# A change to a kernel

A Trainium2 kernel in raw Bass. Each change is traced through the code before it is run; then its result is given, and at the end why.

## The inputs

From the reference program:

~~~python
kernel_name = 'mk_seq_postln_d2_jaxref_r8_b3adc5'
~~~

The reference program's inputs, by name, type and shape:

~~~text
L0_attn_x: float32 [4, 1024, 128]
L0_attn_W_in: float32 [512, 128]
L0_attn_conv_w: float32 [256, 1, 4]
L0_attn_conv_b: float32 [256]
L0_attn_W_x: float32 [33, 256]
L0_attn_W_dt: float32 [256, 1]
L0_attn_b_dt: float32 [256]
L0_attn_A_log: float32 [256, 16]
L0_attn_D_param: float32 [256]
L0_attn_W_out: float32 [128, 256]
L0_ffn_gate_w: float32 [16, 128]
L0_ffn_w_gate_up: float32 [16, 128, 128]
L0_ffn_w_down: float32 [16, 64, 128]
L0_ffn_shared_w_gate: float32 [352, 128]
L0_ffn_shared_w_up: float32 [352, 128]
L0_ffn_shared_w_down: float32 [128, 352]
L0_ffn_shared_gate_w: float32 [1, 128]
L1_attn_W_ih: float32 [80, 128]
L1_attn_W_hh: float32 [80, 20]
L1_attn_b_ih: float32 [80]
L1_attn_b_hh: float32 [80]
L1_attn_W_mu: float32 [3, 20]
L1_attn_b_mu: float32 [3]
L1_attn_W_sig: float32 [1, 20]
L1_attn_b_sig: float32 [1]
L1_ffn_router_w: float32 [4, 128, 4]
L1_ffn_router_b: float32 [4, 4]
L1_ffn_ln_g: float32 [4, 4, 128]
L1_ffn_ln_b: float32 [4, 4, 128]
L1_ffn_w1: float32 [4, 4, 128, 512]
L1_ffn_b1: float32 [4, 4, 512]
L1_ffn_w2: float32 [4, 4, 512, 128]
L1_ffn_b2: float32 [4, 4, 128]
~~~

## The kernel

This version passes the check below. Parts that the changes do not touch are left out, as marked.

~~~python
from contextlib import ExitStack
import concourse.bass as bass
from concourse import mybir
F32 = mybir.dt.float32
BF16 = mybir.dt.bfloat16
ALU = mybir.AluOpType
ACT = mybir.ActivationFunctionType
P = 128
B, T, D = 4, 1024, 128
TAPS = 4
DI, S = 256, 16
NB = DI // P
HALF = 512
NH = T // HALF
CH = 128
NCH = T // CH
CT = B * CH
E0, F0, SH = 16, 64, 352
SB = -(-SH // P)
U0 = E0 * F0 // P + SB
PE_ = 20
L, E1, F1 = 4, 4, 512
FB = F1 // P
# ... lines 24 to 29 left out
        def sem(name):
            return ctx.enter_context(nc.semaphore(name))
        body(nc, A, ctx, sem, out)
def body(nc, A, ctx, sem, out):
    def sbuf(name, shape, dt=F32):
        return ctx.enter_context(nc.sbuf_tensor(name, shape, dt))
    def psum(name, shape, dt=F32):
        return ctx.enter_context(nc.psum_tensor(name, shape, dt))
# ... lines 38 to 69 left out
    ones = sbuf("ones", [P, 1])
# ... lines 71 to 76 left out
    w_down = sbuf("w_down", [P, U0, P])
# ... lines 78 to 90 left out
    res0 = sbuf("res0", [P, CT])
    mid_x = sbuf("mid_x", [P, CT])
    x2 = sbuf("x2", [P, CT])
    xtok = sbuf("xtok", [P, NCH, B, D])
    silu = sbuf("silu", [P, CT])
    hid0 = sbuf("hid0", [P, CT])
# ... lines 97 to 104 stand in the diff
    cell_t = sbuf("cell_t", [96, B])
    w_mu = sbuf("w_mu", [PE_ + 2, 4])
    w_mub = sbuf("w_mub", [PE_ + 2, 4, P])
    steps = sbuf("steps", [P, 2, 2, CH])
    icol = sbuf("icol", [P, NCH])
# ... lines 110 to 116 left out
    xl = sbuf("xl", [P, 2, CT])
# ... lines 118 to 121 left out
    part = sbuf("part", [P, CT])
    at_z, at_q, at_w, at_m, at_s = terms, xhat, hid1, comb_b, xl
# ... lines 124 to 147 left out
    mask1 = sbuf("mask1", [P, B, E1])
    comb1 = sbuf("comb1", [P, B, E1])
# ... lines 150 to 162 stand in the diff
            self.centred, self.square = centred, square
            self.var = sbuf(name + "_var", [P, B])
            self.rstd = sbuf(name + "_rstd", [P, B])
            self.src_ready = sem(name + "_src_ready")
# ... lines 167 to 173 left out
            self.out_done = sem(name + "_out_done")
    n0 = Norm("n0", p_gate, p_up, hid0, silu)
# ... lines 176 to 209 left out
    out_done = sem("m_out_done")
    xm_done = sem("m_xm_done")
    loaded = sem("r_loaded")
# ... lines 213 to 245 left out
    in_gates = sem("l_in_gates")
    gates_done = sem("l_gates_done")
    act_done = sem("l_act_done")
    cand_done = sem("l_cand_done")
    keep_done = sem("l_keep_done")
# ... lines 251 to 258 stand in the diff
    esig_done = sem("a_esig_done")
    mu_done = sem("a_mu_done")
    ab_done = sem("a_ab_done")
    z_done = sem("a_z_done")
# ... lines 263 to 272 stand in the diff
    st_done = sem("a_st_done")
    mv_done = sem("a_mv_done")
# ... lines 275 to 290 left out
    g_summed = sem("f1_summed")
    g_y = sem("f1_y")
    g_x = sem("f1_x")
    NL = L + 1
    UN = E1 * FB
    tile = lambda t, j: t[:, j * P:(j + 1) * P]
    flat = lambda t: t.rearrange("p b t -> p (b t)")
    def norm_pe(nm, n, src, ready, extra=None, early=None):
        pe = nc.tensor
        if early is None:
            pe.wait_ge(*ready)
            nc.tensor.matmul(nm.misc[:, :], mean_w[:, :], src, start=True, stop=True).then_inc(nm.mean_done, 1)
# ... lines 303 to 353 left out
    def choose_dve(n, E, W, bank, bias, logit, left, top, mid, arg, half, mask, comb, tanh_, share_of, s_logit, s_step, s_arg, s_tanh, s_comb):
# ... lines 355 to 359 left out
        else:
            nc.vector.tensor_tensor(logit[:, :, 0:E], found, bias, ALU.add).then_inc(s_step, 1)
# ... lines 362 to 368 left out
        nc.vector.tensor_tensor(mid[:, :, :], top[:, :, 0:1], top[:, :, 1:2], ALU.add).then_inc(s_step, 1)
        dve.wait_ge(s_step, n * 6 + 3)
        nc.vector.scalar_tensor_tensor(out=arg[:, :, :], in0=mid[:, :, :].to_broadcast([P, B, E]), scalar=-0.5,
                                       in1=logit[:, :, 0:E], op0=ALU.mult, op1=ALU.add).then_inc(s_arg, 1)
# ... lines 373 to 385 left out
        nc.vector.tensor_tensor(comb[:, :, :], mask[:, :, :], half[:, :, :], ALU.mult).then_inc(s_comb, 1)
    def choose_act(n, arg, tanh_, s_arg, s_tanh):
        nc.scalar.wait_ge(s_arg, n + 1)
        nc.scalar.activation(tanh_[:, :, :], arg[:, :, :], ACT.Tanh).then_inc(s_tanh, 1)
    def layer0_pe(q):
        pe = nc.tensor
        if not isinstance(q, int) or q:
            pe.wait_ge(n0.out_done, 2 * q)
            pe.wait_ge(xt_ready, q)
# ... lines 395 to 401 stand in the diff
        mm.then_inc(logit_done, 1)
        yield
        nc.tensor.matmul(p_gate[:, :], w_share[:, :].to_broadcast([P, P]), mid_x[:, :], start=True, stop=True)\
            .then_inc(share_done, 1)
        for _ in range(3):
# ... lines 407 to 414 left out
        for u in range(U0):
# ... lines 416 to 418 left out
            nc.tensor.matmul(p_gate[:, :], w_gate[:, u, :], mid_x[:, :], start=True, stop=True).then_inc(gate_done, 1)
# ... lines 420 to 422 left out
            nc.tensor.matmul(p_up[:, :], w_up[:, u, :], mid_x[:, :], start=True, stop=True).then_inc(up_done, 1)
# ... lines 424 to 434 stand in the diff
        pe.wait_ge(n0.out_done, 2 * q + 2)
# ... lines 436 to 441 stand in the diff
        yield from norm_act(n0, 2 * q)
        yield
        act.wait_ge(share_done, q + 1)
        nc.scalar.activation(share[:, :], p_gate[:, :], ACT.Tanh, scale=0.5).then_inc(share_tanh, 1)
# ... lines 446 to 454 left out
        for u in range(U0):
# ... lines 456 to 459 left out
            nc.scalar.activation(silu[:, :], p_gate[:, :], ACT.Tanh, scale=0.5).then_inc(silu_done, 1)
# ... lines 461 to 468 left out
    def layer0_dve(q):
# ... lines 470 to 476 left out
        nc.vector.tensor_scalar(share[:, :], share[:, :], 0.25, 0.25, ALU.mult, ALU.add).then_inc(share_ready, 1)
        yield
        def weigh(u):
# ... lines 480 to 489 left out
            nc.vector.tensor_tensor(hid0w[:, u % 2, :], hid0[:, :], weight, ALU.mult).then_inc(hidw_done, 1)
        for u in range(U0):
# ... lines 492 to 498 left out
            nc.vector.scalar_tensor_tensor(out=hid0[:, :], in0=silu[:, :], scalar=1.0, in1=p_gate[:, :],
                                           op0=ALU.add, op1=ALU.mult).then_inc(act0_done, 1)
# ... lines 501 to 503 left out
            nc.vector.tensor_tensor(hid0[:, :], hid0[:, :], p_up[:, :], ALU.mult).then_inc(hid_done, 1)
            yield
        weigh(U0 - 1)
# ... lines 507 to 513 stand in the diff
    att_slots = lambda q: 17 + q + 1
    past = lambda q: q * (q + 1) // 2
# ... lines 516 to 522 stand in the diff
        pe.wait_ge(mz_taken, min(q + 4, NCH) * NB)
        pe.wait_ge(xm_done, min(q + 3, NCH))
# ... lines 525 to 536 stand in the diff
                weights = at_w[:, i % 2, :]
            else:
                pe.wait_ge(wm_done, q + 1)
                weights = at_m[:, 0, :]
            for j in range(B):
# ... lines 542 to 553 stand in the diff
            mm = nc.tensor.transpose(tile(p_misc1, j), ntok[:, j, :], ident[:, :])
        mm.then_inc(x3t_done, 1)
        yield
        def mean_of_two(n):
            pe.wait_ge(g_summed, n * E1 - 1)
            nc.tensor.matmul(p_misc1[:, :], mean_w[:, :], part[:, :], start=True, stop=False, skip_group_check=True)
            pe.wait_ge(g_weighted, n * E1)
            nc.tensor.matmul(p_misc1[:, :], mean_w[:, :], terms[:, (E1 - 1) % 2, :], start=False, stop=True,
                             skip_group_check=True).then_inc(n1.mean_done, 1)
        for l in range(L):
            n = q * L + l
            src = x3[:, :] if l == 0 else xl[:, l % 2, :]
# ... lines 566 to 579 left out
            pe.wait_ge(n1.out_done, q * NL + l + 1)
            for v in range(UN + 2):
                if v < UN:
                    if v >= 2:
                        pe.wait_ge(g_gelu, n * UN + v - 1)
                    if v == 1:
                        pe.wait_ge(g_combT_taken, n + 1)
                    if v % FB == 0:
                        pe.wait_ge(w1_loaded[v // FB], 16 * (n + 1))
                    nc.tensor.matmul(p_hid[:, v % 2, :], w1[:, v // FB, (v % FB) * P:(v % FB + 1) * P], xhat[:, :],
                                     start=True, stop=True).then_inc(g_h, 1)
                if v >= 2:
                    w = v - 2
                    e, f = w // FB, w % FB
                    pe.wait_ge(g_gelu, n * UN + w + 1)
# ... lines 595 to 598 left out
                    nc.tensor.matmul((p_misc1, p_acc1)[e % 2][:, :], w2[:, e, f, :], hid1[:, w % 2, :],
                                     start=(f == 0), stop=(f == FB - 1)).then_inc(g_y, 1)
                yield
        yield from norm_pe(n1, q * NL + L, xl[:, L % 2, :], (n1.src_ready, (q + 1) * NL), None, lambda: mean_of_two((q + 1) * L))
    def layer1_act(q):
        act = nc.scalar
        for _ in range(3):
            yield
        act.wait_ge(mup_done, q * 4 + 4)
        nc.scalar.activation(esig[:, :], p_hid[:, 1, :], ACT.Exp, scale=-1.0).then_inc(esig_done, 1)
        for _ in range(4):
            yield
        for i in range(q + 1):
            act.wait_ge(z_done, past(q) + i + 1)
            if i:
                act.wait_ge(w_done, past(q) + i)
# ... lines 615 to 625 stand in the diff
        yield
        for l in range(L):
            n = q * L + l
            ln = norm_act(n1, q * NL + l)
            for s_ in range(5):
                next(ln)
                if s_ == 2:
                    choose_act(n, arg1, tanh1, g_arg, g_tanh)
                if s_ == 4:
# ... lines 635 to 637 left out
                    nc.scalar.copy(combT1[:, :], p_hid[0:E1, 1, :]).then_inc(g_combT_taken, 1)
                    act.preload_act_table(ACT.Gelu)
                yield
            for v in range(UN + 2):
                if v < UN:
                    act.wait_ge(g_h, n * UN + v + 1)
                    if v >= 2:
# ... lines 645 to 650 stand in the diff
        dve = nc.vector
        dve.wait_ge(mup_done, q * 4 + 1)
        nc.vector.tensor_scalar(mw[:, 0, :], p_hid[:, 0, :], 0.0, None, ALU.max).then_inc(mup_taken, 1)
        yield
        dve.wait_ge(mup_done, q * 4 + 2)
        nc.vector.tensor_scalar(mw[:, 1, :], p_hid[:, 1, :], 0.0, 1.0 / T, ALU.max, ALU.mult).then_inc(mup_taken, 1)
        yield
        dve.wait_ge(mup_done, q * 4 + 3)
        dve.wait_ge(steps_loaded[q % 2], 16 * (q // 2 + 1))
        nc.vector.scalar_tensor_tensor(out=mdrive[:, :].rearrange("p (b t) -> p b t", b=B),
                                       in0=p_hid[:, 0, :].rearrange("p (b t) -> p b t", b=B), scalar=0.0,
                                       in1=steps[:, q % 2, 0:1, :].to_broadcast([P, B, CH]),
                                       op0=ALU.max, op1=ALU.mult).then_inc(mup_taken, 1)
# ... lines 664 to 666 left out
        nc.vector.tensor_tensor(mdrive[:, :], mdrive[:, :], mw[:, 1, :], ALU.add).then_inc(m_step, 1)
# ... lines 668 to 674 left out
        nc.vector.tensor_scalar(mw[:, 1, :], esig[:, :], 1.0, 0.5 ** 0.5, ALU.add, ALU.mult).then_inc(m_step, 1)
        yield
        dve.wait_ge(m_step, q * 3 + 2)
        nc.vector.tensor_tensor(at_a[:, :].rearrange("p (b t) -> p b t", b=B), mw[:, 1, :].rearrange("p (b t) -> p b t", b=B),
                                steps[:, q % 2, 1:2, :].to_broadcast([P, B, CH]), ALU.mult).then_inc(m_step, 1)
        dve.wait_ge(mu_done, q + 1)
        nc.vector.tensor_tensor(at_b[:, :].rearrange("p (b t) -> p b t", b=B), mu[:, :, 1:CH + 1],
                                mw[:, 1, :].rearrange("p (b t) -> p b t", b=B), ALU.mult).then_inc(ab_done, 1)
# ... lines 683 to 685 left out
        for i in range(q + 3):
            if i <= q:
                if i >= 2:
                    dve.wait_ge(q_done, past(q) + i - 1)
                nc.vector.scalar_tensor_tensor(out=at_z[:, i % 2, :], in0=at_a[:, :], scalar=icol[:, i:i + 1],
                                               in1=at_b[:, :], op0=ALU.mult, op1=ALU.subtract).then_inc(z_done, 1)
            if i == q + 2:
                dve.wait_ge(w_done, past(q + 1))
                nc.vector.tensor_tensor(at_m[:, 0, :].rearrange("p (b t) -> p b t", b=B),
                                        at_w[:, q % 2, :].rearrange("p (b t) -> p b t", b=B),
                                        causal[:, :].rearrange("p (o t) -> p o t", o=1).to_broadcast([P, B, CH]),
                                        ALU.mult).then_inc(wm_done, 1)
# ... lines 698 to 704 stand in the diff
        dve.wait_ge(rn_done, q + 1)
        dve.wait_ge(xt_ready, q + 1)
        for j in range(B):
            mm = nc.vector.scalar_tensor_tensor(out=rtok[:, j, :], in0=tile(p_acc1, j), scalar=rnorm[:, j:j + 1],
                                                in1=xtok[:, bass.ds(q, 1), j, :].rearrange("p o d -> p (o d)"),
                                                op0=ALU.mult, op1=ALU.add)
# ... lines 711 to 722 left out
        nc.vector.tensor_scalar(vtok[:, :], mv[:, :, 1:2].rearrange("p b o -> p (b o)"), EPS, None, ALU.add).then_inc(vt_done, 1)
# ... lines 724 to 732 left out
        for l in range(L):
            n = q * L + l
            src = x3[:, :] if l == 0 else xl[:, l % 2, :]
# ... lines 736 to 742 left out
            def weigh(e):
                m = n * E1 + e
                dve.wait_ge(g_y, n * UN + (e + 1) * FB)
                dve.wait_ge(g_rows_loaded[e // 2], 16 * (n + 1))
                nc.vector.scalar_tensor_tensor(out=terms[:, e % 2, :], in0=(p_misc1, p_acc1)[e % 2][:, :],
                                               scalar=b2[:, l * E1 + e:l * E1 + e + 1], in1=comb_b[:, e, :],
                                               op0=ALU.add, op1=ALU.mult).then_inc(g_weighted, 1)
            def add(e):
                m = n * E1 + e
                dve.wait_ge(g_weighted, m + 1)
# ... lines 753 to 759 stand in the diff
            for v in range(UN + 2):
                if v in (6, 10, 14):
                    weigh((v - 6) // FB)
                if v in (8, 12, 16):
                    add((v - 8) // FB)
# ... lines 765 to 774 stand in the diff
        yield from norm_dve(n1, q * NL + L, xl[:, L % 2, :], (n1.src_ready, (q + 1) * NL), result[:, :])
    def layer1_pool(q):
        pool = nc.gpsimd
# ... lines 778 to 798 stand in the diff
        pool.wait_ge(ss_done, q + 1)
# ... lines 800 to 805 left out
        for _ in range(4):
            yield
        for l in range(L + 1):
            yield from norm_pool(n1, q * NL + l)
            for _ in range(LAYER - 5):
                yield
    def layer0_pool(q):
        yield
        yield from norm_pool(n0, 2 * q)
        for _ in range(6 + 3 * U0):
            yield
# ... lines 817 to 835 stand in the diff
        act = nc.scalar
# ... lines 837 to 845 stand in the diff
            yield
    def lstm_dve(i):
# ... lines 848 to 854 stand in the diff
            dve.wait_ge(cand_done, n + 1)
            nc.vector.scalar_tensor_tensor(out=add_c[32:32 + PE_, :], in0=gate(0), scalar=1.0,
                                           in1=cand[0:PE_, :], op0=ALU.add, op1=ALU.mult).then_inc(keep_done, 1)
            dve.wait_ge(keep_done, 2 * n + 2)
# ... lines 859 to 873 stand in the diff
        x = lambda k: xin[:, u % 2, :, k:k + CH]
        def taps(j, ks):
            for k in ks:
                mm = nc.tensor.matmul(p_hid[:, 1 - j, :].rearrange("p (b t) -> p b t", b=B), w_tap[:, j, k, :], x(k),
# ... lines 878 to 882 left out
        if u > 3:
            pe.wait_ge(g_gelu, (u - 3) * L * UN)
# ... lines 885 to 900 left out
        if u > 3:
            pe.wait_ge(n1.out_done, (u - 3) * NL)
# ... lines 903 to 919 left out
    def mamba_pre_act(u):
# ... lines 921 to 941 left out
        nc.scalar.copy(ssm[:, :], p_hid[0:2 * S + 1, 1, :]).then_inc(ssm_taken, 1)
        act.wait_ge(mz_done, u * NB + 2)
        nc.scalar.activation(zs[:, 1, :], p_misc1[:, :], ACT.Silu).then_inc(mz_taken, 1)
# ... lines 945 to 952 left out
        for _ in range(8):
# ... lines 954 to 967 left out
            .then_inc(rows_loaded[n % ROWS], 16)
# ... lines 969 to 992 stand in the diff
        for j in range(NB):
            dve.wait_ge(soft_exp, u * NB + j + 1)
            nc.vector.tensor_scalar(t_inc[:, j, :], t_abs[:, j, :], 1.0, None, ALU.add).then_inc(soft_inc, 1)
# ... lines 996 to 1029 stand in the diff
            pool.wait_ge(carried, u * NS)
        nc.gpsimd.tensor_tensor(kc[:, :, :, :].rearrange("p j s b -> p (j s b)"), kc[:, :, :, :].rearrange("p j s b -> p (j s b)"),
                                carry[:, :, :, :].rearrange("p j s b -> p (j s b)"), ALU.mult).then_inc(kc_done, 1)
# ... lines 1033 to 1035 left out
    def put_drive(u, k):
# ... lines 1037 to 1043 left out
        nc.gpsimd.tensor_tensor(flat(drive[:, n % 2, :, :]), du[:, j, :], rows[:, (u * S + s_) % ROWS, 0, :], ALU.mult).then_inc(driven, 1)
        pool.wait_ge(driven, n + 1)
        pool.wait_ge(kc_done, u + 1)
        first = drive[:, n % 2, :, 0:1].rearrange("p b o -> p (b o)")
        nc.gpsimd.tensor_tensor(first, first, kc[:, j, s_, :], ALU.add).then_inc(drive_done, 1)
    def mamba_scan_pool(u, early):
        pool = nc.gpsimd
        for k in range(NS):
# ... lines 1052 to 1055 left out
            if not early:
# ... lines 1057 to 1061 left out
                nc.gpsimd.tensor_tensor(y[:, j, :], y[:, j, :], weighed[:, n % 2, :], ALU.add).then_inc(y_summed, 1)
            yield
    def mamba_scan_pe(u, early):
        pe = nc.tensor
        for k in range(NS):
# ... lines 1067 to 1073 left out
            if early:
                pe.wait_ge(weighed_done, n + 1)
                nc.tensor.matmul(p_hid[:, j, :], ident[:, :], weighed[:, n % 2, :], start=False, stop=(k >= NS - NB),
                                 skip_group_check=True).then_inc(y_summed, 1)
# ... lines 1078 to 1132 left out
        for _ in range(3):
# ... lines 1134 to 1182 left out
        for _ in range(12):
# ... lines 1184 to 1194 left out
        for _ in range(12):
# ... lines 1196 to 1216 left out
        for _ in range(12):
# ... lines 1218 to 1227 left out
        for _ in range(12):
# ... lines 1229 to 1245 left out
        for _ in range(12):
            yield
    def layer1_sp(q):
        sp = nc.sync
        for _ in range(att_slots(q)):
# ... lines 1251 to 1254 left out
        for l in range(L):
            n = q * L + l
            for v in range(LAYER):
# ... lines 1258 to 1269 left out
                if w >= 6 and (w - 6) % FB == 0 and e < E1 and n + 1 < NCH * L:
                    sp.wait_ge(g_h, n * UN + (e + 1) * FB)
                    load_w1(n + 1, e)
                    sp.wait_ge(g_y, n * UN + (e + 1) * FB)
                    load_w2(n + 1, e)
                yield
            if n + 1 < NCH * L:
                sp.wait_ge(g_y, (n + 1) * UN)
                load_w1(n + 1, E1 - 1)
                load_w2(n + 1, E1 - 1)
        for _ in range(5):
            yield
        sp.wait_ge(n1.out_done, (q + 1) * NL)
        sp.dma_start(out[:, :, q * CH:(q + 1) * CH], result[:, :].rearrange("p (b t) -> p b t", b=B)).then_inc(stored, 16)
    def nothing(n):
        for _ in range(n):
            yield
# ... lines 1287 to 1293 stand in the diff
        layer0 = of["layer0"](i + 1) if i + 1 < NCH and "layer0" in of else None
# ... lines 1295 to 1311 stand in the diff
                done[what] += 1
        total = max(CH if i < NCH else 0, ends)
        tail = ends - 5
        while slot < total or (u < NCH and done["leave"] <= LEAVE) or (u + 1 < NCH and done["pre"] <= PRE) \
                or (i == 0 and done["fold"] <= fold_slots):
# ... lines 1317 to 1333 stand in the diff
                            next(burst, None)
                    elif done["scan"] % 2 == 0:
                        next(burst, None)
                    if done["scan"] <= SCAN:
# ... lines 1338 to 1345 stand in the diff
                        next(scan, None)
                        done["scan"] += 1
# ... lines 1348 to 1359 stand in the diff
            burst = of["decays"](u) if "decays" in of else nothing(NS)
            yield from get("soft", u, SOFT)
            scan = get("scan", u, SCAN, True)
            for k in range(SCAN):
                if k == 0:
                    for _ in range(6):
# ... lines 1366 to 1373 left out
        for _ in get("pre", 0, PRE):
            pass
        for _ in unit(0):
            pass
        second = unit(1)
        layer0 = of["layer0"](0) if "layer0" in of else nothing(0)
        live = [second, layer0]
        while live:
            live = [g for g in live if next(g, live) is not live]
    def whole(of):
# ... lines 1384 to 1391 stand in the diff
            for dst, name in ((w_in[:, :], "w_inT"), (conv_b[:, :], "conv_bT"), (w_x[:, :, :], "w_xT"), (w_dt[2 * S:2 * S + 1, :], "w_dtT"),
                              (b_dt[:, :], "b_dtT"), (a_neg[:, :, :], "a_logT"), (d_par[:, :], "d_parT"), (ident[:, :], "c_ident"),
# ... lines 1394 to 1396 left out
                         A["conv_wT"].rearrange("(o j) k c -> o (j k c)", o=1).to_broadcast([P, NB * TAPS * P])).then_inc(m_loaded, 16)
            sp.dma_start(xin[:, 0, :, PAD:], A["xT"][:, :, 0:CH]).then_inc(xin_loaded[0], 16)
# ... lines 1399 to 1406 stand in the diff
                sp.dma_start(dst, A[name]).then_inc(loaded_w, 16)
            sp.wait_ge(loaded_w, 4 * 16)
# ... lines 1409 to 1417 left out
            sp.wait_ge(stored, NCH * 16)
        @block.gpsimd
        def _(pool):
            nc.gpsimd.memset(mean_w[:, :], 1.0 / D).then_inc(prep_p, 1)
            nc.gpsimd.memset(ones[:, :], 1.0).then_inc(prep_p, 1)
            nc.gpsimd.memset(minus_half[:, :], -0.5).then_inc(prep_p, 1)
            nc.gpsimd.memset(logit0[:, :, E0:], -NEVER).then_inc(prep_p, 1)
# ... lines 1425 to 1431 stand in the diff
            nc.gpsimd.memset(decay[:, :, :, 0:1], 0.0).then_inc(prep_p, 1)
# ... lines 1433 to 1435 left out
            whole(dict(soft=mamba_soft_pool, scan=mamba_scan_pool, layer0=layer0_pool, layer1=layer1_pool))
        @block.tensor
# ... lines 1438 to 1444 stand in the diff
            whole(dict(of, start=start))
        @block.scalar
        def _(act):
            act.wait_ge(prep_p, 12)
            act.wait_ge(m_loaded, 10 * 16)
            nc.scalar.activation(a_neg[:, :, :], a_neg[:, :, :], ACT.Exp).then_inc(m_prep, 1)
            whole(dict(pre=mamba_pre_act, soft=mamba_soft_act, scan=mamba_scan_act, leave=mamba_leave_act, decays=decays,
                       layer0=layer0_act, layer1=layer1_act, lstm=lstm_act))
        @block.vector
        def _(dve):
            dve.wait_ge(prep_p, 12)
            dve.wait_ge(m_loaded, 10 * 16)
            for j in range(NB):
                for k in range(TAPS):
                    at = (j * TAPS + k) * P
                    nc.vector.tensor_tensor(w_tap[:, j, k, :], w_in[:, j * P:(j + 1) * P], y[:, at // CT, at % CT:at % CT + P],
                                            ALU.mult).then_inc(m_prep, 1)
# ... lines 1462 to 1475 stand in the diff
def kernel(**a):
    import numpy as np
# ... lines 1478 to 1480 left out
    a = {k: np.asarray(v) for k, v in a.items()}
# ... lines 1482 to 1499 left out
    w_ih, w_hh = a["L1_attn_W_ih"], a["L1_attn_W_hh"]
    b_ih, b_hh = a["L1_attn_b_ih"], a["L1_attn_b_hh"]
    wide_ih, wide_hh = np.zeros((D, P), np.float32), np.zeros((PE_ + 2, P), np.float32)
    for at, g in ((0, 0), (32, 1), (64, 3), (96, 2)):
# ... lines 1504 to 1512 left out
    arrays.update({
# ... lines 1514 to 1522 left out
        "w2T": a["L1_ffn_w2"].reshape(L * E1, FB, P, D).transpose(0, 2, 1, 3),
        "w_router1T": a["L1_ffn_router_w"].transpose(1, 0, 2).reshape(D, L * E1),
        "b_router1T": a["L1_ffn_router_b"],
        "ln_gT": a["L1_ffn_ln_g"].reshape(L * E1, D).T,
# ... lines 1527 to 1534 stand in the diff
        "c_steps": np.stack([(j + 1) / T, 1 / (j + 1)]).astype(np.float32).reshape(2, NCH, CH).transpose(1, 0, 2),
# ... lines 1536 to 1538 left out
    for name, v in arrays.items():
        v = np.ascontiguousarray(v)
# ... lines 1541 to 1546 left out
~~~

## The check

Each version is built for the chip and then run in the instruction-level simulator with its race detector on. The run must end, and the outputs must be finite and agree with the reference within bounds. A version can fail by a data race, a semaphore race, a deadlock, NaN or inf, wrong values, a read of memory that it has not written, or a refusal by the build. The simulator fills memory that was never written with NaN and refuses most reads of bytes that still belong to an earlier tile.

## Change 1, to the kernel above

~~~diff
--- before.py
+++ after.py
@@ -97,8 +97,7 @@
     hid0w = sbuf("hid0w", [P, 2, CT])
     w_ih = sbuf("w_ih", [P, P])
     w_hh = sbuf("w_hh", [PE_ + 2, P])
-    hist = sbuf("hist", [PE_ + 2, B, CH + 1])
-    hprev = sbuf("hprev", [PE_ + 2, B, CH])
+    hist = sbuf("hist", [PE_ + 2, 2, B, CH])
     cand = sbuf("cand", [32, B])
     add_c = sbuf("add_c", [64, B])
     cell = sbuf("cell", [64, B])
@@ -150,13 +149,14 @@
     combT1 = sbuf("combT1", [E1, CT])
     x3 = sbuf("x3", [P, CT])
     result = sbuf("result", [P, CT])
-    p_gates = psum("p_gates", [P, B, CH])
+    p_turn = [psum(f"p_turn{k}", [P, CT]) for k in range(2)]
     p_hid = psum("p_hid", [P, 2, CT])
     p_acc1 = psum("p_acc1", [P, CT])
     p_misc1 = psum("p_misc1", [P, CT])
     p_gate = psum("p_gate", [P, CT])
     p_up = psum("p_up", [P, CT])
-    p_acc0 = psum("p_acc0", [P, CT])
+    gate_bank = lambda i: p_turn[i % 2].rearrange("p (b t) -> p b t", b=B)
+    acc0_bank = lambda q: p_turn[q % 2]
     class Norm:
         def __init__(self, name, misc, small, centred, square):
             self.misc, self.small = misc, small
@@ -251,8 +251,7 @@
     cell_done = sem("l_cell_done")
     cell_tanh = sem("l_cell_tanh")
     h_done = sem("l_h_done")
-    h_saved = sem("l_h_saved")
-    h_carried = sem("l_h_carried")
+    h_ready = sem("l_h_ready")
     mup_done = sem("a_mup_done")
     mup_taken = sem("a_mup_taken")
     m_step = sem("a_m_step")
@@ -263,10 +262,9 @@
     q_done = sem("a_q_done")
     w_done = sem("a_w_done")
     wm_done = sem("a_wm_done")
-    ws_done = sem("a_ws_done")
     ctx_part = sem("a_ctx_part")
     sq_done = sem("a_sq_done")
-    ss_summed = sem("a_ss_summed")
+    ss_part = sem("a_ss_part")
     ss_done = sem("a_ss_done")
     rn_done = sem("a_rn_done")
     rt_done = sem("a_rt_done")
@@ -395,7 +393,7 @@
         yield
         yield from norm_pe(n0, 2 * q, xm[:, :], (xm_done, q + 1))
         if isinstance(q, int) and q == 0:
-            pe.wait_ge(loaded, 12 * 16)
+            pe.wait_ge(loaded, 11 * 16)
         pe.wait_ge(n0.out_done, 2 * q + 1)
         for j in range(B):
             mm = nc.tensor.matmul(p_up[:, j * E0:(j + 1) * E0], tile(mid_x, j), w_router0[:, :], start=True, stop=True)
@@ -424,11 +422,13 @@
             yield
             if u:
                 pe.wait_ge(hidw_done, n)
-                nc.tensor.matmul(p_acc0[:, :], w_down[:, u - 1, :], hid0w[:, (u - 1) % 2, :],
+                if u == 1 and q > 1:
+                    pe.wait_ge(h_done, (q - 1) * CH)
+                nc.tensor.matmul(acc0_bank(q)[:, :], w_down[:, u - 1, :], hid0w[:, (u - 1) % 2, :],
                                  start=(u == 1), stop=False).then_inc(down_done, 1)
             yield
         pe.wait_ge(hidw_done, (q + 1) * U0)
-        nc.tensor.matmul(p_acc0[:, :], w_down[:, U0 - 1, :], hid0w[:, (U0 - 1) % 2, :],
+        nc.tensor.matmul(acc0_bank(q)[:, :], w_down[:, U0 - 1, :], hid0w[:, (U0 - 1) % 2, :],
                          start=False, stop=True).then_inc(down_done, 1)
         yield
         yield from norm_pe(n0, 2 * q + 1, res0[:, :], (n0.src_ready, q + 1))
@@ -436,6 +436,12 @@
         for j in range(B):
             mm = nc.tensor.transpose(p_up[:, j * P:(j + 1) * P], tile(x2, j), ident[:, :])
         mm.then_inc(xt_done, 1)
+        yield
+        if q == 0:
+            pe.wait_ge(loaded, 11 * 16)
+        pe.wait_ge(n0.src_ready, q + 1)
+        nc.tensor.matmul(gate_bank(q), w_ih[:, :], x2[:, :].rearrange("p (b t) -> p b t", b=B),
+                         start=True, stop=False, skip_group_check=True).then_inc(in_gates, 1)
     def layer0_act(q):
         act = nc.scalar
         yield
@@ -507,7 +513,7 @@
         dve.wait_ge(down_done, (q + 1) * U0)
         if not isinstance(q, int) or q:
             dve.wait_ge(in_gates, q)
-        nc.vector.tensor_tensor(res0[:, :], mid_x[:, :], p_acc0[:, :], ALU.add).then_inc(n0.src_ready, 1)
+        nc.vector.tensor_tensor(res0[:, :], mid_x[:, :], acc0_bank(q)[:, :], ALU.add).then_inc(n0.src_ready, 1)
         yield
         yield from norm_dve(n0, 2 * q + 1, res0[:, :], (n0.src_ready, q + 1), x2[:, :])
     LAYER = UN + 7
@@ -516,7 +522,7 @@
     FOLD = 19 + 3 * U0
     def layer1_pe(q):
         pe = nc.tensor
-        pe.wait_ge(h_saved, q + 1)
+        pe.wait_ge(h_done, (q + 1) * CH)
         if not isinstance(q, int) or q:
             pe.wait_ge(n1.out_done, q * NL)
         pe.wait_ge(dt_taken, min(q + 4, NCH) * NB)
@@ -525,12 +531,18 @@
         for g in range(4):
             if g >= 2:
                 pe.wait_ge(mup_taken, q * 4 + (g - 1))
-            nc.tensor.matmul(p_hid[:, g % 2, :], w_mub[:, g, :], hprev[:, :, :], start=True, stop=True).then_inc(mup_done, 1)
+            nc.tensor.matmul(p_hid[:, g % 2, :], w_mub[:, g, :], hist[:, q % 2, :, :], start=True, stop=True).then_inc(mup_done, 1)
             yield
         for _ in range(6):
             yield
         pe.wait_ge(xt_ready, q + 1)
         pe.wait_ge(esig_done, q + 1)
+        def squares(i):
+            pe.wait_ge(sq_done, past(q) + i + 1)
+            for j in range(B):
+                mm = nc.tensor.matmul(p_misc1[:, j:j + 1], tile(at_s[:, i % 2, :], j), ones[:, :],
+                                      start=(i == 0 and j == 0), stop=False, skip_group_check=True)
+            mm.then_inc(ss_part, 1)
         for i in range(q + 1):
             if i < q:
                 pe.wait_ge(w_done, past(q) + i + 1)
@@ -542,12 +554,12 @@
                 mm = nc.tensor.matmul(tile(p_acc1, j), tile(weights, j), xtok[:, i, j, :],
                                  start=(i == 0 and j == 0), stop=False, skip_group_check=True)
             mm.then_inc(ctx_part, 1)
-            yield
-        pe.wait_ge(ws_done, past(q + 1))
-        for j in range(B):
-            mm = nc.tensor.matmul(p_misc1[:, j:j + 1], tile(at_s[:, 1, :], j), ones[:, :], start=True, stop=True)
-        mm.then_inc(ss_summed, 1)
-        for _ in range(6):
+            if i:
+                squares(i - 1)
+            yield
+        squares(q)
+        yield
+        for _ in range(5):
             yield
         pe.wait_ge(nt_done, q + 1)
         for j in range(B):
@@ -615,11 +627,19 @@
             nc.scalar.activation(at_q[:, :], at_z[:, i % 2, :], ACT.Square).then_inc(q_done, 1)
             if i >= 2:
                 act.wait_ge(ctx_part, past(q) + i - 1)
-                act.wait_ge(sq_done, past(q) + i - 1)
             act.wait_ge(q_done, past(q) + i + 1)
             nc.scalar.activation(at_w[:, i % 2, :], at_q[:, :], ACT.Exp, scale=-1.0).then_inc(w_done, 1)
-            yield
-        for _ in range(9):
+            if i < q:
+                if i >= 2:
+                    act.wait_ge(ss_part, past(q) + i - 1)
+                nc.scalar.activation(at_s[:, i % 2, :], at_q[:, :], ACT.Exp, scale=-2.0).then_inc(sq_done, 1)
+            yield
+        yield
+        act.wait_ge(wm_done, q + 1)
+        if q >= 2:
+            act.wait_ge(ss_part, past(q) + q - 1)
+        nc.scalar.activation(at_s[:, q % 2, :], at_m[:, 0, :], ACT.Square).then_inc(sq_done, 1)
+        for _ in range(8):
             yield
         act.wait_ge(x3t_done, q + 1)
         nc.scalar.copy(x3[:, :], p_misc1[:, :]).then_inc(n1.src_ready, 1)
@@ -645,6 +665,8 @@
                         act.wait_ge(g_y, n * UN + v - 1)
                     nc.scalar.activation(hid1[:, v % 2, :], p_hid[:, v % 2, :], ACT.Gelu,
                                          bias=b1f[:, l * UN + v:l * UN + v + 1]).then_inc(g_gelu, 1)
+                    if v == UN - 1 and l < L - 1 and q + 3 < NCH:
+                        act.preload_act_table(ACT.Exp)
                 yield
         yield from norm_act(n1, q * NL + L)
     def layer1_dve(q):
@@ -698,7 +720,7 @@
             yield
         yield
         yield
-        dve.wait_ge(ss_summed, q + 1)
+        dve.wait_ge(ss_part, past(q + 1))
         nc.vector.tensor_scalar(ss[:, :], p_misc1[:, 0:B], 1e-24, None, ALU.max).then_inc(ss_done, 1)
         yield
         yield
@@ -753,7 +775,10 @@
                 if e:
                     dve.wait_ge(g_summed, m)
                 done = e == E1 - 1
-                nc.vector.tensor_tensor(xl[:, (l + 1) % 2, :] if done else part[:, :], part[:, :] if e else src,
+                first = part[:, :] if l == L - 1 else src
+                if e == 0 and l == L - 1:
+                    dve.wait_ge(g_x, q + 1)
+                nc.vector.tensor_tensor(xl[:, (l + 1) % 2, :] if done else part[:, :], part[:, :] if e else first,
                                         terms[:, e % 2, :], ALU.add).then_inc(n1.src_ready if done else g_summed, 1)
                 if done:
                     dve.sem_inc(g_summed, 1)
@@ -765,10 +790,8 @@
                 if v == UN + 1:
                     weigh(E1 - 1)
                     add(E1 - 1)
-                if l == L - 1 and v == 2 * FB + 3:
-                    dve.wait_ge(g_summed, n * E1 + 1)
-                    nc.vector.tensor_tensor(part[:, :], part[:, :], x3[:, :], ALU.add).then_inc(g_x, 1)
-                    dve.wait_ge(g_x, q + 1)
+                if l == L - 1 and v == 4:
+                    nc.vector.tensor_tensor(part[:, :], src, x3[:, :], ALU.add).then_inc(g_x, 1)
                 yield
         if not isinstance(q, int) or q:
             dve.wait_ge(stored, q * 16)
@@ -778,21 +801,6 @@
         for _ in range(8):
             yield
         for i in range(q + 1):
-            if i < q:
-                pool.wait_ge(w_done, past(q) + i + 1)
-                weights = at_w[:, i % 2, :]
-            else:
-                pool.wait_ge(wm_done, q + 1)
-                weights = at_m[:, 0, :]
-            square, total = at_s[:, 0, :], at_s[:, 1, :]
-            if i:
-                pool.wait_ge(ws_done, past(q) + i)
-            nc.gpsimd.tensor_tensor(square if i else total, weights, weights, ALU.mult).then_inc(sq_done, 1)
-            pool.wait_ge(sq_done, past(q) + i + 1)
-            if i:
-                nc.gpsimd.tensor_tensor(total, total, square, ALU.add).then_inc(ws_done, 1)
-            else:
-                pool.sem_inc(ws_done, 1)
             yield
         yield
         yield
@@ -817,19 +825,12 @@
         yield from norm_pool(n0, 2 * q + 1)
     def lstm_pe(i):
         pe = nc.tensor
-        pe.wait_ge(n0.out_done, 2 * i + 2)
-        if not isinstance(i, int) or i:
-            pe.wait_ge(h_carried, i + 2)
-            pe.wait_ge(cand_done, i * CH)
-            pe.wait_ge(act_done, i * CH)
-        else:
-            pe.wait_ge(h_carried, 2)
-        nc.tensor.matmul(p_gates[:, :, :], w_ih[:, :], x2[:, :].rearrange("p (b t) -> p b t", b=B),
-                         start=True, stop=False, skip_group_check=True).then_inc(in_gates, 1)
+        pe.wait_ge(h_ready, 2)
         for t in range(CH):
-            if t:
+            if i or t:
                 pe.wait_ge(h_done, i * CH + t)
-            nc.tensor.matmul(p_gates[:, :, t:t + 1], w_hh[:, :], hist[:, :, t:t + 1],
+            before = hist[:, i % 2, :, t - 1:t] if t else hist[:, 1 - i % 2, :, CH - 1:CH]
+            nc.tensor.matmul(gate_bank(i)[:, :, t:t + 1], w_hh[:, :], before,
                              start=False, stop=False, skip_group_check=True).then_inc(gates_done, 1)
             yield
     def lstm_act(i):
@@ -837,9 +838,9 @@
         for t in range(CH):
             n = i * CH + t
             act.wait_ge(gates_done, n + 1)
-            gates = p_gates[0:96, :, t:t + 1].rearrange("p b o -> p (b o)")
+            gates = gate_bank(i)[0:96, :, t:t + 1].rearrange("p b o -> p (b o)")
             nc.scalar.activation(gates, gates, ACT.Tanh, scale=0.5).then_inc(act_done, 1)
-            nc.scalar.activation(cand[:, :], p_gates[96:128, :, t:t + 1].rearrange("p b o -> p (b o)"), ACT.Tanh)\
+            nc.scalar.activation(cand[:, :], gate_bank(i)[96:128, :, t:t + 1].rearrange("p b o -> p (b o)"), ACT.Tanh)\
                 .then_inc(cand_done, 1)
             act.wait_ge(cell_done, n + 1)
             nc.scalar.activation(cell_t[64:64 + PE_, :], cell[32:32 + PE_, :], ACT.Tanh, scale=0.5).then_inc(cell_tanh, 1)
@@ -848,7 +849,7 @@
         dve = nc.vector
         for t in range(CH):
             n = i * CH + t
-            gate = lambda at: p_gates[at:at + PE_, :, t:t + 1].rearrange("p b o -> p (b o)")
+            gate = lambda at: gate_bank(i)[at:at + PE_, :, t:t + 1].rearrange("p b o -> p (b o)")
             dve.wait_ge(act_done, n + 1)
             nc.vector.scalar_tensor_tensor(out=gate(32), in0=gate(32), scalar=1.0,
                                            in1=cell[32:32 + PE_, :], op0=ALU.add, op1=ALU.mult).then_inc(keep_done, 1)
@@ -859,15 +860,12 @@
             nc.vector.scalar_tensor_tensor(out=cell[32:32 + PE_, :], in0=gate(32), scalar=0.5,
                                            in1=add_c[32:32 + PE_, :], op0=ALU.mult, op1=ALU.add).then_inc(cell_done, 1)
             dve.wait_ge(cell_tanh, n + 1)
-            nc.vector.scalar_tensor_tensor(out=hist[0:PE_, :, t + 1:t + 2], in0=p_gates[64:64 + PE_, :, t:t + 1],
+            if t == 0 and i > 1:
+                dve.wait_ge(mup_done, 4 * (i - 1))
+            nc.vector.scalar_tensor_tensor(out=hist[0:PE_, i % 2, :, t:t + 1], in0=gate_bank(i)[64:64 + PE_, :, t:t + 1],
                                            scalar=1.0, in1=cell_t[64:64 + PE_, :].rearrange("p (b o) -> p b o", o=1),
                                            op0=ALU.add, op1=ALU.mult).then_inc(h_done, 1)
             yield
-        dve.wait_ge(h_done, (i + 1) * CH)
-        if not isinstance(i, int) or i:
-            dve.wait_ge(mup_done, 4 * i)
-        nc.vector.tensor_copy(hprev[0:PE_, :, :], hist[0:PE_, :, 1:CH + 1]).then_inc(h_saved, 1)
-        nc.vector.tensor_copy(hist[0:PE_, :, 0:1], hist[0:PE_, :, CH:CH + 1]).then_inc(h_carried, 1)
     PRE = 11
     def mamba_pre_pe(u):
         pe = nc.tensor
@@ -969,24 +967,25 @@
     def rows_ready(eng, u, s_):
         n = u * S + s_
         eng.wait_ge(rows_loaded[n % ROWS], 16 * (n // ROWS + 1))
-    SOFT = 9
+    SOFT = 13
     def mamba_soft_act(u):
         act = nc.scalar
         for j in range(NB):
             act.wait_ge(dt_abs, u * NB + j + 1)
             nc.scalar.activation(t_abs[:, j, :], t_abs[:, j, :], ACT.Exp, scale=-1.0).then_inc(soft_exp, 1)
+            yield
         yield
         yield
         for j in range(NB):
             act.wait_ge(soft_step, u * NB + j + 1)
             nc.scalar.activation(t_abs[:, j, :], t_abs[:, j, :], ACT.Ln, bias=1.0).then_inc(soft_ln, 1)
-        yield
-        for _ in range(4):
+        act.preload_act_table(ACT.Exp)
+        for _ in range(6):
             yield
         act.wait_ge(kc_arg, (u + 1) * NB)
         nc.scalar.activation(kc[:, :, :, :], kc[:, :, :, :], ACT.Exp).then_inc(kc_exp, 1)
-        yield
-        yield
+        for _ in range(3):
+            yield
     def mamba_soft_dve(u):
         dve = nc.vector
         yield
@@ -996,34 +995,36 @@
             dve.wait_ge(soft_inc, u * NB + j + 1)
             nc.vector.scalar_tensor_tensor(out=t_inc[:, j, :], in0=t_inc[:, j, :], scalar=-1.0, in1=t_abs[:, j, :],
                                            op0=ALU.add, op1=ALU.subtract).then_inc(soft_step, 1)
+            yield
         yield
         yield
         yield
         for j in range(NB):
             dve.wait_ge(soft_fixed, u * NB + j + 1)
             nc.vector.tensor_tensor(flat(delta[:, j, :, :]), flat(delta[:, j, :, :]), t_abs[:, j, :], ALU.add).then_inc(delta_done, 1)
+            yield
             dve.wait_ge(delta_done, u * NB + j + 1)
             nc.vector.tensor_tensor(du[:, j, :], flat(delta[:, j, :, :]), xd[:, j, :], ALU.mult).then_inc(du_done, 1)
             yield
-        yield
-        yield
-        yield
+        for _ in range(3):
+            yield
     def mamba_soft_pool(u):
         pool = nc.gpsimd
-        for _ in range(3):
+        for _ in range(5):
             yield
         for j in range(NB):
             pool.wait_ge(soft_ln, u * NB + j + 1)
             nc.gpsimd.tensor_tensor(t_abs[:, j, :], t_abs[:, j, :], t_inc[:, j, :], ALU.subtract).then_inc(soft_fixed, 1)
-        yield
-        yield
-        yield
+            yield
         for j in range(NB):
             pool.wait_ge(delta_done, u * NB + j + 1)
             nc.gpsimd.tensor_tensor(kc[:, j, :, :], a_neg[:, j, :].rearrange("p (s o) -> p s o", o=1).to_broadcast([P, S, B]),
                                     delta[:, j, :, 0:1].rearrange("p b o -> p o b").to_broadcast([P, S, B]),
                                     ALU.mult).then_inc(kc_arg, 1)
             nc.gpsimd.tensor_scalar(y[:, j, :], xd[:, j, :], d_par[:, j:j + 1], None, ALU.mult).then_inc(y_begun, 1)
+            yield
+            if j == 0:
+                yield
         yield
         pool.wait_ge(kc_exp, u + 1)
         if u:
@@ -1287,7 +1288,8 @@
     SCAN, LEAVE = 2 * NS, 3
     EARLY = 2
     PREP = NB * TAPS + 2
-    def period(i, of):
+    L0_AT = 4
+    def period(i, of, soft):
         lstm = of.get("lstm")
         lstm = lstm(i) if lstm and 0 <= i < NCH else nothing(CH if 0 <= i < NCH else 0)
         layer1 = of["layer1"](i - 1) if i >= 1 else None
@@ -1295,17 +1297,18 @@
         fold = of["fold"]() if i == 0 and "fold" in of else None
         u = i + 2
         early = False
-        get = lambda what, n, *a: of[what](u, *a) if what in of else nothing(n)
-        soft = scan = leave = None
+        get = lambda what, n, u, *a: of[what](u, *a) if what in of else nothing(n)
+        scan = leave = pre = soft_next = None
         if u < NCH:
-            soft, scan, leave = get("soft", SOFT), get("scan", SCAN, early), get("leave", LEAVE, early)
-        pre = (of["pre"](u + 1) if "pre" in of else nothing(PRE)) if u + 1 < NCH else None
+            scan, leave = get("scan", SCAN, u, early), get("leave", LEAVE, u, early)
+        if u + 1 < NCH:
+            pre, soft_next = get("pre", PRE, u + 1), get("soft", SOFT, u + 1)
         burst = of["decays"](u) if u < NCH and "decays" in of else nothing(NS)
-        ends = att_slots(i - 1) + L * LAYER + 5 if layer1 else 0
-        done = dict(soft=0, scan=0, leave=0, fold=0, pre=0)
+        att = att_slots(i - 1) if layer1 else 0
+        ends = att + L * LAYER + 5 if layer1 else 0
+        done = dict(scan=0, leave=0, fold=0, pre=0, soft=0)
         fold_slots = 3 * L * E1 + 12 + 1
         slot = 0
-        more = True
         def advance(g, what, n):
             if done[what] <= n:
                 next(g, None)
@@ -1317,17 +1320,18 @@
             next(lstm, None)
             if layer1:
                 next(layer1, None)
-            att = att_slots(i - 1) if layer1 else 0
             o = (slot - att) % LAYER
             heavy = layer1 is not None and slot >= att and 6 <= o < LAYER - 1 and slot < tail
-            if layer0 and (layer1 is None or slot * 15 % 32 < 15 or slot >= CH):
+            if layer0 and not (heavy and slot < CH) and slot >= (L0_AT if layer1 else 0):
                 next(layer0, None)
             if i == 0:
                 advance(fold, "fold", fold_slots) if fold else done.__setitem__("fold", done["fold"] + 1)
+            if u + 1 < NCH and done["pre"] > PRE:
+                advance(soft_next, "soft", SOFT)
             if u < NCH:
-                if done["soft"] <= SOFT:
-                    if layer1 is None or slot >= 6:
-                        advance(soft, "soft", SOFT)
+                if soft[1] <= SOFT:
+                    next(soft[0], None)
+                    soft[1] += 1
                 elif layer1 is None:
                     if done["scan"] == 0:
                         for _ in range(6):
@@ -1338,8 +1342,8 @@
                         advance(scan, "scan", SCAN)
                 elif heavy:
                     advance(scan, "scan", SCAN)
-                if layer1 and att - 2 <= slot < tail - 2:
-                    for _ in range({21: 1, 22: 1, 0: 1, 1: 2, 2: 1, 3: 1, 4: 1}.get(o, 0)):
+                if layer1 and att - 1 <= slot < tail - 2:
+                    for _ in range({22: 1, 0: 2, 1: 2, 2: 2, 3: 1}.get(o, 0)):
                         next(burst, None)
                 if slot >= tail and (done["scan"] > SCAN or (layer1 and done["scan"] >= SCAN)) and done["leave"] <= LEAVE:
                     if done["scan"] == SCAN:
@@ -1348,12 +1352,11 @@
                     advance(leave, "leave", LEAVE)
             if u + 1 < NCH and (slot >= tail if i else done["leave"] > LEAVE - 1 and done["fold"] > fold_slots):
                 advance(pre, "pre", PRE)
-            if slot == CH - 1:
-                next(lstm, None)
             slot += 1
         for g in (layer1, layer0):
             for _ in g or ():
                 pass
+        return [soft_next, done["soft"]]
     def opening(of):
         get = lambda what, u, n, *a: of[what](u, *a) if what in of else nothing(n)
         def unit(u):
@@ -1384,8 +1387,9 @@
         opening(of)
         if "start" in of:
             of["start"]()
+        soft = [of["soft"](2) if "soft" in of else nothing(SOFT), 0]
         for i in range(NCH + 1):
-            period(i, of)
+            soft = period(i, of, soft)
     with nc.Block() as block:
         @block.sync
         def _(sp):
@@ -1399,8 +1403,7 @@
             load_x(1)
             for dst, name in ((w_router0[:, :], "w_router0T"), (w_share[:, :], "w_shareT"),
                               (w_gate[:, :, :], "w_gateT"), (w_up[:, :, :], "w_upT"), (w_down[:, :, :], "w_downT"),
-                              (w_ih[:, :], "w_ihT"), (w_hh[:, :], "w_hhT"), (hist[PE_:PE_ + 2, :, :], "c_ones"),
-                              (hprev[PE_:PE_ + 2, :, :], "c_ones2"),
+                              (w_ih[:, :], "w_ihT"), (w_hh[:, :], "w_hhT"), (hist[PE_:PE_ + 2, :, :, :], "c_ones"),
                               (w_mu[:, :], "w_muT"), (icol[:, :], "c_icol"), (causal[:, :], "c_causal")):
                 sp.dma_start(dst, A[name]).then_inc(loaded, 16)
             for dst, name in ((ln_g[:, :], "ln_gT"), (ln_b[:, :], "ln_bT"), (b1[:, :], "b1T"), (b2[:, :], "b2T")):
@@ -1425,7 +1428,7 @@
             nc.gpsimd.memset(logit1[:, :, 4:8], NEVER).then_inc(prep_p, 1)
             nc.gpsimd.memset(logit1[:, :, 8:16], -NEVER).then_inc(prep_p, 1)
             nc.gpsimd.memset(cell[:, :], 0.0).then_inc(prep_p, 1)
-            nc.gpsimd.memset(hist[0:PE_, :, 0:1], 0.0).then_inc(h_carried, 1)
+            nc.gpsimd.memset(hist[0:PE_, 1, :, CH - 1:CH], 0.0).then_inc(h_ready, 1)
             nc.gpsimd.memset(mu[:, :, CH:CH + 1], 0.0).then_inc(prep_p, 1)
             nc.gpsimd.memset(xin[:, 0, :, 0:PAD], 0.0).then_inc(prep_p, 1)
             nc.gpsimd.memset(w_dt[0:2 * S, :], 0.0).then_inc(prep_p, 1)
@@ -1438,7 +1441,7 @@
         def _(pe):
             pe.wait_ge(prep_p, 12)
             def start():
-                pe.wait_ge(loaded, 12 * 16)
+                pe.wait_ge(loaded, 11 * 16)
                 pe.wait_ge(loaded_w, 9 * 16)
                 pe.wait_ge(prep_v, 3)
             of = dict(pre=mamba_pre_pe, scan=mamba_scan_pe, leave=mamba_leave_pe, fold=fold_pe, layer0=layer0_pe, layer1=layer1_pe, lstm=lstm_pe)
@@ -1462,14 +1465,14 @@
             dve.wait_ge(m_prep, 1 + NB * TAPS)
             nc.vector.tensor_scalar(a_neg[:, :, :], a_neg[:, :, :], -1.0, None, ALU.mult).then_inc(m_prep, 1)
             def start():
-                dve.wait_ge(loaded, 12 * 16)
+                dve.wait_ge(loaded, 11 * 16)
                 dve.wait_ge(loaded_w, 9 * 16)
                 nc.vector.tensor_scalar(w_hh[0:PE_, :], w_hh[0:PE_, :], 0.5, None, ALU.mult).then_inc(prep_v, 1)
                 nc.vector.tensor_scalar(w_mu[0:PE_, :], w_mu[0:PE_, :], 0.5, None, ALU.mult).then_inc(prep_v, 1)
                 dve.wait_ge(prep_v, 2)
                 nc.vector.tensor_copy(w_mub[:, :, :], w_mu[:, :].rearrange("p (n o) -> p n o", o=1).to_broadcast([PE_ + 2, 4, P]))\
                     .then_inc(prep_v, 1)
-                dve.sem_inc(h_carried, 1)
+                dve.sem_inc(h_ready, 1)
             of = dict(soft=mamba_soft_dve, scan=mamba_scan_dve, leave=mamba_leave_dve, fold=fold_dve, layer0=layer0_dve,
                       layer1=layer1_dve, lstm=lstm_dve)
             whole(dict(of, start=start))
@@ -1527,8 +1530,7 @@
         "ln_bT": a["L1_ffn_ln_b"].reshape(L * E1, D).T,
         "b1T": a["L1_ffn_b1"].reshape(L * E1 * FB, P).T,
         "b2T": a["L1_ffn_b2"].reshape(L * E1, D).T,
-        "c_ones": np.ones((2, B, CH + 1), np.float32),
-        "c_ones2": np.ones((2, B, CH), np.float32),
+        "c_ones": np.ones((2, 2, B, CH), np.float32),
         "c_icol": (np.arange(P)[:, None] + P * np.arange(NCH)[None]).astype(np.float32),
         "c_causal": (np.arange(CH)[None] >= np.arange(P)[:, None])
         .astype(_mybir.dt.np(BF16)),
~~~

### Trace

1. Hunks in diff order, no judgement.
   - `hist` becomes [22, 2, B, CH]; `hprev` goes.
   - `p_gates` and `p_acc0` become `p_turn[0..1]`, selected by `gate_bank(i)` and `acc0_bank(q)`.
   - `h_saved`/`h_carried` become `h_ready`; `ws_done`/`ss_summed` become `ss_part`.
   - `loaded` counts go 12 to 11.
   - `layer0_pe`: `h_done` wait at `u == 1`, down-projection into `acc0_bank(q)`, the `w_ih` matmul moved to its end.
   - `layer0_dve` reads `acc0_bank(q)`.
   - `layer1_pe`: reads `hist[:, q % 2]`; new `squares(i)` accumulates into `p_misc1[:, 0:4]`.
   - `layer1_act`: writes `at_s` (alias `xl`), two `sq_done` sources, waits on `ss_part`; an Exp table preload.
   - `layer1_dve`: waits `ss_part`; `g_x` moves to v == 4, `add(0)` of the last layer starts from `part`.
   - `layer1_pool`: squares removed.
   - LSTM: new banks, `hist` halves, copies at the end removed.
   - Soft stage: 13 slots, spread.
   - `period`: carries `soft` across periods, new burst table, `L0_AT`.
   - Loads, memset, `start`, `c_ones` follow the renames.

2. Are the loads still counted right? The `loaded` list is `w_router0, w_share, w_gate, w_up, w_down, w_ih, w_hh, hist, w_mu, icol, causal`: 11 DMAs, 11*16. `c_ones` is (2, 2, 4, 128), the shape of `hist[PE_:PE_ + 2, :, :, :]`. Closed.

3. Are the turned banks safe? PSUM holds 2 + 2 + 4 = 8 banks, as before. In period i the LSTM uses bank i % 2 and layer0(i+1) the other. Layer0 q = 2 first writes bank 0 after `pe.wait_ge(h_done, (q - 1) * CH)` = 128, the last step of lstm(0). `h_done` follows `cell_tanh`, `cell_done`, `keep_done` and `cand_done`, so ScalarE and VectorE are finished with that bank. The gate matmul then overwrites acc0 after `pe.wait_ge(n0.src_ready, q + 1)`, raised by the VectorE read of acc0. It follows the `n0.out_done` wait for x2. `start=True` clears the bank's bits, and the recurrent matmuls add. Closed by those two waits.

4. Who writes `hist` before the first read? lstm(0), t = 0 reads `hist[:, 1, :, 127:128]`: rows 0..19 from the Pool memset (`h_ready` 1), rows 20..21 from the DMA. `h_ready` 2 also needs the VectorE `start`. lstm(2), t = 0 overwrites half 0 after `mup_done` 4, the end of layer1(0)'s four matmuls. For i = 7 the wait is 24, layer1(5). Closed.

5. Does the last layer's sum change? At v == 4, `part = src + x3`; `add(0)` at v = 8 waits `g_x` q + 1 and adds terms 0 to it. The total still holds x3 once. `mean_of_two` reads `part` after `add(2)`. It holds.

6. Do the soft slots line up? ScalarE: exp at 0, 1; ln at 4; kc exp at 10; 13 yields. VectorE: steps at 1, 2; delta at 6, 8; du at 7, 9. Pool: fixed at 5, 6; kc at 7, 9; kc wait at 11. Every wait on another engine looks to an earlier slot. Carried-over soft takes at most 14 slots, done before att - 1 (17 at the least). The burst gives 4*1 + 4*7 = 32 = NS. Closed, as far as the printed lines go.

7. Accumulation of `squares`: only i = 0, j = 0 starts. It clears the bank's bits, so columns 1..3 are overwritten, then later i add. `ss_part` rises by one per i, to past(q+1), which VectorE awaits. Values are w squared, as exp(-2q). The arithmetic is right.

8. Can the new `ss_part` waits be met in queue order? Every period slot issues, on each engine, `next(lstm, None)` and then `next(layer1, None)`. The slot of each piece is needed.
   - PE layer1: g = 0..3 at slots 0..3, six yields at 4..9, so iteration i is at slot 10 + i. `squares(i - 1)` is issued in iteration i, so squares(k) is at slot 11 + k.
   - ScalarE layer1: three yields, esig at slot 3, four yields, so iteration i is at slot 7 + i. The final Square is at slot 9 + q.
   - Cross-check: x3t on PE is at 17 + q (11 + q, one yield, five more), and the copy on ScalarE at 9 + q + 8 = 17 + q. The offsets agree.

9. Early trips. q = 0 and q = 1 take no `ss_part` wait on ScalarE. q = 2: no i satisfies i >= 2 and i < 2. The final Square at ScalarE slot 11 waits `past(2) + 1` = 4, squares(0), at PE slot 11. PE's LSTM matmul of slot 11 needs step 10, already issued on ScalarE at slot 10. This passes.

10. q = 3 (period 4, LSTM live with i = 4). ScalarE iteration i = 2, slot 9: `if i < q:` holds, and `act.wait_ge(ss_part, past(q) + i - 1)` asks for 6 + 1 = 7. Earlier chunks gave 1 + 2 + 3 = 6, so squares(0) of q = 3 is needed, at PE slot 11. In front of it on PE in slot 11 stands lstm_pe t = 11: `pe.wait_ge(h_done, i * CH + t)` = 523, which needs steps 0..10 complete. Step 10 needs `gates_done` and then the two gate activations and the cell tanh of lstm_act t = 10, queued on ScalarE in slot 10, behind the stalled wait of slot 9.

11. Is there a way round? ScalarE is strict FIFO by the Trainium skill's TensorE page, so slot 10 cannot pass the wait. TensorE may only pull weight loads ahead; its matmuls keep program order, and the wait stands in that stream. No other instruction increments `ss_part`. The old `ctx_part` wait shows the margin: context(0) is at PE slot 10, whose LSTM matmul needs only step 9, issued on ScalarE before its layer1 part of slot 9. `squares` is one slot later, and that slot closes the cycle: ScalarE on `ss_part`, PE on `h_done`, VectorE on `act_done` of step 10.

12. One more place: Exp with scale -2 reads `at_q` after `w_done` is raised, while the next Square rewrites `at_q`, and in `layer1_act` itself the only wait on ScalarE's own work before that Square is `act.wait_ge(w_done, past(q) + i)`. `sq_done` is not awaited. That is a write after a read on one FIFO engine; the Trainium skill gives the stale case for read-after-write and does not say that this order fails. It remains possible at q = 7, where no LSTM step, with its `act_done` and `cell_done` waits, stands between the two.

13. Buffers of `at_s`: i >= 2 overwrites after squares(i - 2), and `xl` of the previous chunk was last read by VectorE before z_done. No race there.

14. Weighing: the cycle at q = 3, slots 9 to 11, is certain on every schedule, since it rests on program order alone. The `at_q` reuse is only a possibility. The forecast is that the run will stop in period 4 with ScalarE, TensorE and VectorE waiting on one another.

Verdict before the run: it deadlocks (chance of passing: 5 in 100).

### Result

The version deadlocked.

~~~text
DeadlockException: Deadlock detected!
simulate(): machine quiescent with 59 timeline(s) still parked — deadlock:
  core 0 I-15595: parked on SemWait { wait: SyncWait { sync_type: semaphore, id: 222, ant_name: Some("a_ss_part"), wait_mode: sem_ge_imm, wait_value: Some(7), wait_reg: None }, receive_overhead_ns: 8 }
  core 0 I-27698: parked on SemWait { wait: SyncWait { sync_type: semaphore, id: 203, ant_name: Some("l_act_done"), wait_mode: sem_ge_imm, wait_value: Some(523), wait_reg: None }, receive_overhead_ns: 7 }
[cut]
~~~

## Trying a fix

Step 10 found this: ScalarE is parked on `a_ss_part` at 7, q = 3, i = 2, and VectorE on `l_act_done` at 523; the message is cut after these. A repair must issue `squares(0)` in context(0)'s slot. Step 12's unguarded `at_q` reuse is mended too.

~~~diff
--- before.py
+++ after.py
@@ -555,6 +555,6 @@
                                  start=(i == 0 and j == 0), stop=False, skip_group_check=True)
             mm.then_inc(ctx_part, 1)
-            if i:
-                squares(i - 1)
+            if i < q:
+                squares(i)
             yield
         squares(q)
@@ -625,4 +625,5 @@
             if i:
                 act.wait_ge(w_done, past(q) + i)
+                act.wait_ge(sq_done, past(q) + i)
             nc.scalar.activation(at_q[:, :], at_z[:, i % 2, :], ACT.Square).then_inc(q_done, 1)
             if i >= 2:
~~~

`squares(i - 2)` moves to TensorE slot 8 + i, whose LSTM matmul needs only step 7 + i, queued on ScalarE before the wait of that slot. Its input comes from ScalarE slot 5 + i. The last `squares(q)` stays after the loop, so `ss_part` still reaches `past(q + 1)`. The added `sq_done` wait counts earlier ScalarE work only. The remaining risk is a fault in later periods or left-out lines that the stop in period 4 hid; a pass is more likely than not. Chance of passing: 72 in 100.

The patched version passed the check.

The run confirms that `squares(i)` in iteration i ends the deadlock; the patched version was not run on a chip. The patch cures it and keeps the change, giving up one slot between the Exp with scale -2.0 and `squares`. "A repair must issue `squares(0)`" there is false: ScalarE could issue that Exp one iteration later, before the next Square. The added `sq_done` wait, not tested alone, gives up overlap of adjacent activations.

## Why change 1 failed

The rule: a wait on an in-order queue may not depend on work queued behind it, by any path through the other queues. It comes from the code's slot order and from the Trainium skill's TensorE page, by which ScalarE is strict FIFO and TensorE keeps its matmuls in order.

The kernel before change 1 squared on Pool, and its ScalarE wait on `ctx_part` looked one TensorE slot ahead, to an LSTM matmul whose step was already issued on ScalarE. A chip would hang too, since the cycle rests on program order and semaphores; not run there.

The trace in hindsight. Steps 8 to 11 decided it, and their slot counts hold when recounted, with q = 2 safe. The TensorE wait on `h_done` 523 is not among the printed lines.

Step 13's "last read by VectorE before z_done" rests on left-out norm lines, and step 6's NS = 32 on a left-out constant; the later pass does not isolate them. The `at_q` reuse of step 12 was issued for q = 1 and q = 2, and begun for q = 3, before the stop; there an LSTM step between the Exp and the next Square orders them, so the missing race report leaves q = 7, which has no LSTM, unsettled. The patched version does not have it: it adds `act.wait_ge(sq_done, past(q) + i)` before the next Square.

To carry over. When work moves to another in-order queue and a wait on its result is added, tabulate the slot of producer and waiter, and check that neither the producer nor anything queued before it needs, directly or through other queues, work queued behind the waiter, starting at the first trip on which the wait is live.
